# Two-level tap filter, ReLU linear attention and top-1 expert routing

A Trainium2 kernel in raw Bass, and a series of changes to it. Each change is traced through the code, then its result is given.

The kernel filters pairs of batch items on PE, normalises them, runs ReLU linear attention and scores eight experts, with `run_steps` overlapping the conv of the next pair, the attention of the current one, the projection of the previous one and the routing of an older one. Rows are placed into expert regions of `sorted_rows`, and `run_tiles` then multiplies tiles of 128 rows by their expert's weights and scatters the results. The qkv, projection and expert products split each operand into a rounded part and a remainder, prepared by ACT and DVE. PSUM banks b4 to b7 are reused several times per step. Engines are ordered by semaphores whose awaited counts follow from the step number: with B = 16, NP is 8 and steps run from -1 to 9.

## The inputs

The reference program's inputs, by name, type and shape:

~~~text
x: float32 [16, 750, 256]
L0_tok_h0: float32 [8]
L0_attn_qkv_weight: float32 [768, 256]
L0_attn_proj_weight: float32 [256, 256]
L0_attn_proj_bias: float32 [256]
L0_ffn_gate_w: float32 [8, 256]
L0_ffn_expert_w: float32 [8, 256, 256]
~~~

## The kernel

This version passes the check below. Parts that the changes do not touch are left out, as marked.

~~~python
from contextlib import ExitStack
import concourse.bass as bass
from concourse import mybir
F32 = mybir.dt.float32
F32R = mybir.dt.float32r
BF16 = mybir.dt.bfloat16
I32 = mybir.dt.int32
U32 = mybir.dt.uint32
ALU = mybir.AluOpType
ACT = mybir.ActivationFunctionType
AX_X = mybir.AxisListType.X
P = 128
C = 256
KC = C // P
TAPS = 8
GRP = 32
HD = 8
E = 8
EPS = 1e-5
DEN_EPS = 1e-15
TILES = 3072 // P + E - 1
REGION = 3072 + P
BIG = 1 << 20
RSTD, SHIFT, TOKEN = C, C + 1, C + 2
ROW = C + 3
RING = 8
WLEAD = RING - 1
CONSTS = {}
# ... lines 29 to 33 left out
NCONST = _at
def audio_tower(nc, x, h0, wqkvT, wprojT, bias, gateT, wexpT, const_c, tap_c, out):
    B, N, _ = x.shape
    NL1 = (N + TAPS - 1) // 2
    NT = (NL1 + TAPS - 1) // 2
    NJ = NT // GRP
    NP = B // 2
    TT = 2 * NT // P
    Q = 2 * NJ
    LEAD = 3 * (TAPS - 2)
    SPAN = 4 * (GRP - 1) + 3 * (TAPS - 1) + 1
    EXTRA = SPAN - P
    FIRST = P - EXTRA
    MID = 2 * (GRP - 1) + TAPS
    RANK = 448
    NG = C // GRP
    HPG = P // HD
# ... lines 51 to 54 left out
    NTOK = B * NT
    assert NTOK == 3072
    sorted_rows = nc.dram_tensor("sorted_rows", (E * REGION, ROW), F32, kind="Internal").ap()
    with ExitStack() as ctx:
        def sb(name, shape, dt=F32):
            return ctx.enter_context(nc.sbuf_tensor(name, shape, dt))
        def sem(name):
            return ctx.enter_context(nc.semaphore(name))
        def two(name, shape, dt=F32):
            return [sb(f"{name}{i}", shape, dt) for i in range(2)]
# ... lines 65 to 70 left out
        def const(name):
            return consts[:, CONSTS[name][0]:CONSTS[name][1]]
# ... lines 73 to 133 left out
        banks = [ctx.enter_context(nc.psum_tensor(f"bank{i}", [P, 2, 512], F32)) for i in range(2)]
# ... lines 135 to 137 left out
        b4, b5, b6, b7 = [ctx.enter_context(nc.psum_tensor(f"ps{i}", [P, 512], F32)) for i in range(4, 8)]
# ... lines 139 to 152 left out
        S = {n: sem(n) for n in names}
        block = ctx.enter_context(nc.Block())
        def run_steps(eng, step):
            step(-1, 1, 1, now=False, prev=False, old=False)
            step(0, 0, 1, prev=False, old=False)
            step(1, 1, 2, old=False)
            step(2, 0, 2)
            with eng.Fori(1, NP // 2 - 1) as i:
                step(i * 2 + 1, 1, i + 2)
                step(i * 2 + 2, 0, i + 2)
            step(NP - 1, 1, NP // 2 + 1, nxt=False)
            step(NP, 0, NP // 2 + 1, nxt=False, now=False)
            step(NP + 1, 1, NP // 2 + 2, nxt=False, now=False, prev=False)
        def run_tiles(eng, tile):
            for j in range(-3, RING):
                tile(j, j % RING, j // RING)
            with eng.Fori(1, (TILES - 3) // RING) as i:
                for u in range(RING):
                    tile(i * RING + u, u, i)
            for j in range((TILES - 3) // RING * RING, TILES):
                tile(j, j % RING, j // RING)
        fetched = [0]
        def fetch(eng, n, offsets, max_val):
            fetched[0] += 1
            regs = [eng.alloc_register(f"offset{fetched[0]}_{i}") for i in range(n)]
            eng.load(regs, offsets)
            return [eng.snap(r, donate=True, min_val=0, max_val=max_val) for r in regs]
        def there(k):
            return not isinstance(k, int) or 0 <= k < TILES
        @block.sync
        def _(sp):
            sp.dma_start(taps[:, :], tap_c).then_inc(S["taps_loaded"], 16)
            sp.dma_start(h0_bc[:, :], h0.rearrange("(a k) -> a k", a=1).to_broadcast([MID, TAPS])).then_inc(S["taps_loaded"], 16)
            def load(s, a):
                xs = xp[s]
                sp.dma_start(xb[a][:, 0:Q:NJ, :], xs[0:P, :, :]).then_inc(x_loaded[a], 16)
                for b in range(2):
                    sp.dma_start(xb[a][:, NJ * b + 1:NJ * (b + 1), :],
                                 xs[FIRST:N, b, :].rearrange("(j p) c -> p j c", p=P)).then_inc(x_loaded[a], 16)
# ... lines 192 to 197 left out
            sp.dma_start(wproj, wprojT.rearrange("(k p) o -> p k o", p=P)).then_inc(S["wproj_loaded"], 16)
            sp.dma_start(gate[:, :, :], gateT.rearrange("(k p) o -> p k o", p=P)).then_inc(S["wproj_loaded"], 16)
            sp.wait_ge(S["filt_levels"], 1)
            sp.dma_start(wexp, wexpT[0:P, :]).then_inc(S["wexp_loaded"], 16)
            sp.wait_ge(S["zero_ready"], 1)
            margins = sorted_rows.rearrange("(e r) c -> r e c", r=REGION)[0:P, :, :]
            sp.dma_start(margins, zero_row[:, :].rearrange("p (a c) -> p a c", a=1).to_broadcast([P, E, ROW])).then_inc(S["margin_stored"], 16)
            def step(s, a):
                sp.wait_ge(S["conv_done"], s + 2)
                load(s + 3, 1 - a)
            step(-1, 1)
            step(0, 0)
            sp.wait_ge(S["wexp_split"], 1)
            sp.dma_start(wexp, wexpT[P:, :]).then_inc(S["wexp_loaded"], 16)
            with sp.Fori(0, NP // 2 - 2) as i:
                step(i * 2 + 1, 1)
# ... lines 214 to 218 left out
            def load_rows(k0, tiles, read_before):
                starts_at = fetch(sp, tiles, r_off[0:1, bass.ds(k0, tiles)], (E - 1) * REGION + NTOK)
                for u in range(tiles):
                    if read_before:
                        sp.wait_ge(S["y_ready"], k0 + u - (RING - 1))
                    sp.dma_start(srow[u], sorted_rows[bass.ds(starts_at[u], P), :]).then_inc(srow_loaded[u], 16)
# ... lines 225 to 231 left out
        def _(pool):
            nc.gpsimd.memset(levels[:, :], 0.0).then_inc(S["levels_zero"], 1)
            nc.gpsimd.memset(warm_rows[:, :], 0.0).then_inc(S["warm_rows_zero"], 1)
            nc.gpsimd.memset(w_off[:, :], 0)
            nc.gpsimd.memset(r_off[:, :], 0)
# ... lines 237 to 249 left out
            pool.wait_ge(S["rank_consts"], 1)
            def step(s, a, turn, now=True, prev=True, nxt=True, old=True):
                n = 1 - a
                if isinstance(s, int) and s in (0, 1):
                    pool.wait_ge(S["wexp_loaded"], 16 * (s + 1))
                    own_channel = wexp.rearrange("p (e c) -> p e c", c=C)[:, :, s * P:(s + 1) * P]
                    nc.gpsimd.tensor_tensor(own_channel, own_channel, ident.rearrange("p (a c) -> p a c", a=1).to_broadcast([P, E, P]), ALU.add).then_inc(S["wexp_plus"], 1)
                if old:
                    pool.wait_ge(S["onehot_ready"], s - 1)
# ... lines 259 to 278 left out
                if nxt:
# ... lines 280 to 282 left out
                    for t in range(TT):
                        ins = nc.gpsimd.tensor_tensor(hb[n][:, t * C:(t + 1) * C], h[n][:, t * C:(t + 1) * C],
                                                      bias_bc[:, :], ALU.add)
                    ins.then_inc(S["hb_ready"], 1)
            run_steps(pool, step)
            def tile(j, u, turn):
                if there(j):
                    pool.wait_ge(S["y_ready"], j + 1)
                    pool.nop(nofuse=True)
                    pool.indirect_dma_start(out_rows, bass.IndirectOffsetOnAxis(ap=token[u][:, 0:1], axis=0),
                                            y[u], None, bounds_check=NTOK - 1, oob_is_err=False
                                            ).then_inc(y_stored[u], 16)
            run_tiles(pool, tile)
        @block.scalar
        def _(act):
            act.wait_ge(S["filt_ps"], 1)
            nc.scalar.activation(filt[:, :, :], b4[:, 0:3 * GRP].rearrange("p (m o) -> p m o", o=GRP), ACT.Copy).then_inc(S["filt_ready"], 1)
            for k in range(KC):
                act.wait_ge(S["wqkv_loaded"], 16 * KC)
                nc.scalar.activation(wqkv_hi[:, k, :], wqkv[k], ACT.Copy).then_inc(S["wqkv_hi_ready"], 1)
            def norm(dst, src, rstd, shift, ready):
                for t in range(TT):
                    nc.scalar.activation(dst[:, t, :], src(t), ACT.Identity, bias=shift(t), scale=rstd(t)).then_inc(S[ready], 1)
            def x2T_out(s, a):
                act.wait_ge(S["t2_done"], s - 1)
                nc.scalar.activation(x2T[a][:, :, :], tr_ps[:, :, 0:TT * P], ACT.Copy).then_inc(S["x2T_ready"], 1)
            def experts_hi(k):
                act.wait_ge(S["wexp_plus"], k + 1)
                nc.scalar.activation(wexp_hi[:, k, :], wexp, ACT.Copy).then_inc(S["wexp_hi_ready"], 1)
            def heads(ap):
                return ap.rearrange("p (g c) -> p g c", c=GRP)
            def step(s, a, turn, now=True, prev=True, nxt=True, old=True):
                n = 1 - a
                if nxt:
                    act.wait_ge(S["conv_done"], s + 2)
                    if prev:
                        act.wait_ge(S["hb_ready"], s)
                    if isinstance(s, int) and s == 0:
                        nc.scalar.activation(h[n][:, 0:2 * C], b6[:, :], ACT.Copy)
                        nc.scalar.activation(h[n][:, 2 * C:], first_tiles[2], ACT.Copy).then_inc(S["h_ready"], 1)
                    else:
                        nc.scalar.activation(h[n][:, :], conv_flat[:, 0:TT * C], ACT.Copy).then_inc(S["h_ready"], 1)
                if old and now:
                    x2T_out(s, a)
                if prev:
                    for m, bank in enumerate((b4, b5)):
                        act.wait_ge(S["at_done"], KC * (s - 1) + m + 1)
                        nc.scalar.activation(attT_hi[n][:, m, :], bank[:, 0:TT * P], ACT.Copy).then_inc(S["attT_hi_ready"], 1)
                if old and not now:
                    x2T_out(s, a)
                if nxt:
                    act.wait_ge(S["var1_ready"], s + 2)
                    nc.scalar.activation(std1[n][:, :], mv1[n][:, :, 1], ACT.Sqrt, bias=eps_t[:, 0:1]).then_inc(S["std1_ready"], 1)
                    act.wait_ge(S["shift1_ready"], s + 2)
                    norm(xn1[n], lambda t: h[n][:, t * C:(t + 1) * C], lambda t: rstd1[n][:, t:t + 1],
                         lambda t: shift1[n][:, t:t + 1], "xn1_ready")
                if isinstance(s, int) and s == 0:
                    act.wait_ge(S["wproj_loaded"], 32)
                    nc.scalar.activation(wproj_hi[:, :, :], wproj, ACT.Copy).then_inc(S["wproj_hi_ready"], 1)
                    experts_hi(0)
                if now:
                    act.wait_ge(S["kv_ones"], 4)
                    act.wait_ge(S["kv_done"], TT * s + 1)
                    nc.scalar.activation(kv[a][:, 0, :, 0:GRP], heads(b7[:, :]), ACT.Relu).then_inc(S["kv_ready"], 1)
                    act.wait_ge(S["kv_done"], TT * s + 2)
                    nc.scalar.activation(kv[a][0:64, 1, :, 0:GRP], heads(b4[0:64, :]), ACT.Relu)
                    nc.scalar.activation(kv[a][64:P, 2, :, 0:GRP], heads(b4[64:P, :]), ACT.Relu).then_inc(S["kv_ready"], 1)
                    act.wait_ge(S["kv_done"], TT * s + 3)
                    nc.scalar.activation(kv[a][:, 3, :, 0:GRP], heads(b5[:, :]), ACT.Relu).then_inc(S["kv_ready"], 1)
                    act.wait_ge(S["q_done"], KC * s + 1)
                    nc.scalar.activation(qT[a][:, 0, :], b6[:, 0:TT * P], ACT.Relu).then_inc(S["q0_ready"], 1)
                    act.wait_ge(S["q_done"], KC * s + 2)
                    nc.scalar.activation(qT[a][:, 1, :], b7[:, 0:TT * P], ACT.Relu).then_inc(S["q1_ready"], 1)
                if isinstance(s, int) and s == 1:
                    experts_hi(1)
                if nxt:
                    act.wait_ge(S["t1_done"], s + 2)
                    nc.scalar.activation(xT_hi[n][:, :, :], tr_ps[:, :, 0:TT * P], ACT.Copy).then_inc(S["xT_hi_ready"], 1)
                if prev:
                    act.wait_ge(S["var2_ready"], s)
                    nc.scalar.activation(std2[n][:, :], mv2[n][:, :, 1], ACT.Sqrt, bias=eps_t[:, 0:1]).then_inc(S["std2_ready"], 1)
                    act.wait_ge(S["shift2_ready"], s)
                    norm(xn2[n], lambda t: row[n][:, t, 0:C], lambda t: row[n][:, t, RSTD:RSTD + 1],
                         lambda t: row[n][:, t, SHIFT:SHIFT + 1], "xn2_ready")
            run_steps(act, step)
            def tile(j, u, turn):
                if there(j + 1):
                    v = (u + 1) % 4
                    act.wait_ge(S["st_done"], j + 2)
                    nc.scalar.activation(sT_hi[v], (b4, b5)[v % 2][:, 0:C].rearrange("p (k t) -> p k t", k=KC), ACT.Copy).then_inc(S["sT_hi_ready"], 1)
                if there(j + 3):
                    r, v = (u + 3) % RING, (u + 3) % 4
                    act.wait_ge(srow_loaded[r], 16 * (turn + 1 + (u + 3) // RING))
                    nc.scalar.activation(sxn[v], srow[r][:, 0:C], ACT.Identity, bias=srow[r][:, SHIFT:SHIFT + 1],
                                         scale=srow[r][:, RSTD:RSTD + 1]).then_inc(S["sxn_ready"], 1)
            run_tiles(act, tile)
        @block.vector
        def _(dve):
# ... lines 381 to 383 left out
            for k in range(TAPS):
                nc.vector.tensor_scalar(tap_terms[:, k, :], taps[:, :], float(k), h0_bc[:, k:k + 1], ALU.is_equal, ALU.mult).then_inc(S["filt_terms"], 1)
            dve.wait_ge(S["filt_terms"], TAPS)
            dve.wait_ge(S["levels_zero"], 1)
# ... lines 388 to 390 left out
            for k in range(KC):
                dve.wait_ge(S["wqkv_hi_ready"], k + 1)
                nc.vector.tensor_tensor(wqkv_lo[:, k, :], wqkv[k], wqkv_hi[:, k, :].bitcast(F32), ALU.subtract).then_inc(S["wqkv_split"], 1)
            def stats(src, st, cnt, done):
                for t in range(TT):
                    nc.vector.bn_stats(st[:, t, :], src(t)).then_inc(S[done], 1)
            def mean_var(st, mv, cnt, done, ready):
                dve.wait_ge(S[done], TT * cnt)
                dve.nop(nofuse=True)
                for t in range(TT):
                    ins = nc.vector.bn_aggr(mv[:, t, :], st[:, t, :])
                ins.then_inc(S[ready], 1)
            def rstd_shift(mv, std, rstd, shift, cnt, std_ready, rstd_ready, shift_ready):
                dve.wait_ge(S[std_ready], cnt)
                nc.vector.reciprocal(rstd, std[:, :]).then_inc(S[rstd_ready], 1)
                dve.wait_ge(S[rstd_ready], cnt)
                nc.vector.scalar_tensor_tensor(shift, mv[:, :, 0], -1.0, rstd, ALU.mult, ALU.mult).then_inc(S[shift_ready], 1)
            def choose(s, a):
                sc3 = b6[:, 0:TT * E].rearrange("p (t e) -> p t e", e=E)
                k3 = key[a][:, :].rearrange("p (t e) -> p t e", e=E)
                o3 = onehot[a][:, :].rearrange("p (t e) -> p t e", e=E)
                def spread(v):
                    return v[:, :].rearrange("p (t o) -> p t o", o=1).to_broadcast([P, TT, E])
                dve.wait_ge(S["score_done"], s - 1)
                nc.vector.tensor_reduce(smax[a][:, :], sc3, AX_X, ALU.max).then_inc(S["smax_ready"], 1)
                dve.wait_ge(S["smax_ready"], s - 1)
                nc.vector.tensor_tensor(k3, sc3, spread(smax[a]), ALU.is_equal).then_inc(S["eq_ready"], 1)
                dve.wait_ge(S["eq_ready"], s - 1)
                nc.vector.tensor_tensor(key[a][:, :], key[a][:, :], const("tie"), ALU.mult).then_inc(S["key_ready"], 1)
                dve.wait_ge(S["key_ready"], s - 1)
                nc.vector.tensor_reduce(kmax[a][:, :], k3, AX_X, ALU.max).then_inc(S["kmax_ready"], 1)
                dve.wait_ge(S["kmax_ready"], s - 1)
                nc.vector.tensor_tensor(o3, k3, spread(kmax[a]), ALU.is_equal).then_inc(S["onehot_ready"], 1)
            def places(s, a):
                dve.wait_ge(S["rank_done"], s - 1)
                nc.vector.tensor_tensor(place[a][:, :], conv_ps[:, 1, RANK:RANK + TT * E], onehot[a][:, :], ALU.mult).then_inc(S["place_ready"], 1)
                dve.wait_ge(S["place_ready"], s - 1)
                nc.vector.tensor_reduce(pos_sum[a][:, :], place[a][:, :].rearrange("p (t e) -> p t e", e=E), AX_X, ALU.add).then_inc(S["pos_summed"], 1)
                dve.wait_ge(S["pos_summed"], s - 1)
                nc.vector.tensor_copy(pos[a][:, :], pos_sum[a][:, :]).then_inc(S["pos_ready"], 1)
            def step(s, a, turn, now=True, prev=True, nxt=True, old=True):
# ... lines 432 to 436 left out
                if prev:
                    for m, bank in enumerate((b4, b5)):
                        dve.wait_ge(S["attT_hi_ready"], KC * (s - 1) + m + 1)
                        nc.vector.tensor_tensor(attT_lo[n][:, m, :], bank[:, 0:TT * P], attT_hi[n][:, m, :].bitcast(F32), ALU.subtract).then_inc(S["attT_lo_ready"], 1)
                if nxt:
                    rstd_shift(mv1[n], std1[n], rstd1[n][:, :], shift1[n][:, :], s + 2, "std1_ready", "rstd1_ready", "shift1_ready")
                if old and now:
                    choose(s, a)
                if isinstance(s, int) and s == 0:
                    dve.wait_ge(S["wproj_hi_ready"], 1)
                    nc.vector.tensor_tensor(wproj_lo[:, :, :], wproj, wproj_hi[:, :, :].bitcast(F32), ALU.subtract).then_inc(S["wproj_split"], 1)
                if isinstance(s, int) and s in (0, 2):
                    k = s // 2
                    dve.wait_ge(S["wexp_hi_ready"], k + 1)
                    nc.vector.tensor_tensor(wexp_lo[:, k, :], wexp, wexp_hi[:, k, :].bitcast(F32), ALU.subtract).then_inc(S["wexp_split"], 1)
                if now:
                    dve.wait_ge(S["vk_done"], s + 1)
                    vk = b6[:, 0:4 * (GRP + 1)].rearrange("p (i e) -> p i e", e=GRP + 1)
                    bd_all = bd[a][:, :, :, :].rearrange("p b m e -> p (b m) e")
                    for i in range(4):
                        nc.vector.tensor_tensor(bd_all[:, i, 0:P].rearrange("p (g e) -> p g e", e=GRP),
                                                vk[:, i:i + 1, 0:GRP].to_broadcast([P, P // GRP, GRP]),
                                                mask[:, 0:P].rearrange("p (g e) -> p g e", e=GRP), ALU.mult)
                    nc.vector.tensor_tensor(bd_all[:, :, P:], mask[:, P:].rearrange("p (a e) -> p a e", a=1).to_broadcast([P, 4, HPG]),
                                            vk[:, :, GRP:].to_broadcast([P, 4, HPG]), ALU.mult).then_inc(S["bd_ready"], 1)
                if old and now:
                    places(s, a)
                if prev:
                    dve.wait_ge(S["hb_ready"], s)
                    if not (isinstance(s, int) and s < 3):
                        dve.wait_ge(scattered[n], 16 * TT * (turn - 2))
                    dve.wait_ge(S["proj_done"], 2 * s - 1)
                    nc.vector.tensor_tensor(row[n][:, 0:2, 0:C], b4[:, :].rearrange("p (t c) -> p t c", c=C),
                                            hb[n][:, 0:2 * C].rearrange("p (t c) -> p t c", c=C), ALU.add).then_inc(S["h2_ready"], 1)
                    dve.wait_ge(S["proj_done"], 2 * s)
                    nc.vector.tensor_tensor(row[n][:, 2, 0:C], b5[:, 0:C], hb[n][:, 2 * C:3 * C], ALU.add).then_inc(S["h2_ready"], 1)
                    dve.wait_ge(S["h2_ready"], 2 * s)
                    stats(lambda t: row[n][:, t, 0:C], stats2[n], s, "stats2_done")
                if prev:
                    mean_var(stats2[n], mv2[n], s, "stats2_done", "var2_ready")
                if nxt:
                    dve.wait_ge(S["xT_hi_ready"], s + 2)
                    nc.vector.tensor_tensor(xT_lo[n][:, :, :], tr_ps[:, :, 0:TT * P], xT_hi[n][:, :, :].bitcast(F32), ALU.subtract).then_inc(S["xT_lo_ready"], 1)
                if prev:
                    rstd_shift(mv2[n], std2[n], row[n][:, :, RSTD], row[n][:, :, SHIFT], s, "std2_ready", "rstd2_ready", "shift2_ready")
                if old and not now:
                    choose(s, a)
                    places(s, a)
                if now:
                    nds = [bank[:, 0:KC * (P + HPG)].rearrange("p (m e) -> p m e", e=P + HPG) for bank in (b7, b4, b5)]
                    for t, nd in enumerate(nds):
                        dve.wait_ge(S["vkq_done"], TT * s + t + 1)
                        nc.vector.tensor_scalar_add(den[a][:, t, :].rearrange("p (m e) -> p m e", e=HPG), nd[:, :, P:], DEN_EPS).then_inc(S["den_copied"], 1)
                    for t in range(TT):
                        dve.wait_ge(S["den_copied"], TT * s + t + 1)
                        nc.vector.reciprocal(rden[a][:, t, :], den[a][:, t, :]).then_inc(S["rden_ready"], 1)
                    for t, nd in enumerate(nds):
                        dve.wait_ge(S["rden_ready"], TT * s + t + 1)
                        for m in range(KC):
                            ins = nc.vector.tensor_tensor(
                                att[a][:, t, m * P:(m + 1) * P].rearrange("p (g e) -> p g e", e=HD),
                                nd[:, m, 0:P].rearrange("p (g e) -> p g e", e=HD),
                                rden[a][:, t, m * HPG:(m + 1) * HPG].rearrange("p (g o) -> p g o", o=1).to_broadcast([P, HPG, HD]),
                                ALU.mult)
                        ins.then_inc(S["att_ready"], 1)
            run_steps(dve, step)
            steps = [0]
            def link(ins):
                steps[0] += 1
                ins.then_inc(S["plan_step"], 1)
                dve.wait_ge(S["plan_step"], steps[0])
            def over(v, n, m):
                return v.rearrange("p (a m) -> p a m", a=1).to_broadcast([P, n, m])
            def each(v, n, m):
                return v.rearrange("p (n a) -> p n a", a=1).to_broadcast([P, n, m])
            F = NTOK // P
# ... lines 513 to 533 left out
            nc.vector.tensor_scalar(w_off[:, WLEAD:WLEAD + TILES], expert[:, :], float(E - 1), float(C), ALU.min, ALU.mult)
            nc.vector.tensor_scalar(skip[:, :], twice[:, :], const("lane"), float(BIG), ALU.is_gt, ALU.mult).then_inc(S["plan_ready"], 1)
            dve.wait_ge(S["plan_ready"], 1)
            def tile(j, u, turn):
                if there(j + 1):
                    v = (u + 1) % 4
                    dve.wait_ge(S["sT_hi_ready"], j + 2)
                    nc.vector.tensor_tensor(sT_lo[v], (b4, b5)[v % 2][:, 0:C].rearrange("p (k t) -> p k t", k=KC),
                                            sT_hi[v].bitcast(F32), ALU.subtract).then_inc(S["sT_lo_ready"], 1)
                if there(j):
                    if not (isinstance(j, int) and j < RING):
                        dve.wait_ge(y_stored[u], 16 * turn)
                    nc.vector.tensor_tensor(token[u][:, :], srow[u][:, TOKEN:TOKEN + 1], skip[:, bass.ds(j, 1)], ALU.add)
                    dve.wait_ge(S["expert_done"], j + 1)
                    nc.vector.tensor_tensor(y[u], (b6, b7)[u % 2][:, 0:C], srow[u][:, 0:C], ALU.add).then_inc(S["y_ready"], 1)
            run_tiles(dve, tile)
        @block.tensor
        def _(pe):
# ... lines 552 to 554 left out
            nc.tensor.matmul(b4[:, GRP:2 * GRP], levels[:, 0:P], second[:, :], start=True, stop=True)
            nc.tensor.matmul(b4[:, 2 * GRP:3 * GRP], levels[:, P:2 * P], second[:, :], start=True, stop=True).then_inc(S["filt_ps"], 1)
            pe.wait_ge(S["filt_ready"], 1)
            def conv(a, x_count, tiles):
                pe.wait_ge(x_loaded[a], x_count)
                def rows(q, further):
                    t, g = divmod(q, 4)
                    inner = 0 < q % NJ < NJ - 1
                    return nc.tensor.matmul(tiles[t][GRP * g:GRP * (g + 1), :],
                                            filt[:, 2 if further else 0 if q % NJ == 0 else 1, :],
                                            xb[a][:, q + 1 if further else q, :], start=not further,
                                            stop=further or not inner, tile_position=(0, GRP * g))
                for q, further in [(0, 0), (1, 0), (2, 0), (3, 0), (4, 0), (1, 1), (2, 1), (3, 1), (4, 1), (5, 0),
                                   (6, 0), (7, 0), (8, 0), (9, 0), (10, 0), (11, 0), (8, 1), (9, 1), (10, 1), (7, 1)]:
                    ins = rows(q, bool(further))
                ins.then_inc(S["conv_done"], 1)
            def flip(dst, src, s_ready, base):
                for t in range(TT):
                    pe.wait_ge(S[s_ready], base + t + 1)
                    for m in range(KC):
                        ins = nc.tensor.transpose(dst(m)[:, t * P:(t + 1) * P], src[:, t, m * P:(m + 1) * P], ident)
                return ins
            def split_product(o, lhsT, rhs):
                terms = [(l, r, k) for k in range(KC) for l, r in ((0, 0), (0, 1), (1, 0))]
                for i, (l, r, k) in enumerate(terms):
                    ins = nc.tensor.matmul(o, lhsT[l](k), rhs[r](k), start=i == 0, stop=i == len(terms) - 1)
                return ins
            def warm_up(n):
                for _ in range(n):
                    nc.tensor.matmul(b5[:, :], warm_rows[:, 0:P], warm_rows[:, :], start=True, stop=True)
            def second_norm_flip(s, a):
                flip(lambda m: tr_ps[:, m, :], xn2[a], "xn2_ready", TT * (s - 2)).then_inc(S["t2_done"], 1)
            def scores(s, a):
                pe.wait_ge(S["x2T_ready"], s - 1)
                for t in range(TT):
                    for k in range(KC):
                        ins = nc.tensor.matmul(b6[:, t * E:(t + 1) * E], x2T[a][:, k, t * P:(t + 1) * P], gate[:, k, :],
                                               start=k == 0, stop=k == KC - 1)
                ins.then_inc(S["score_done"], 1)
            def keys_values(s, a, t, bank):
                split_product(bank[:, :], [lambda k, x=x: x[:, k, t * P:(t + 1) * P] for x in (xT_hi[a], xT_lo[a])],
                              [lambda k, w=w: w[:, k, C:] for w in (wqkv_hi, wqkv_lo)]).then_inc(S["kv_done"], 1)
            def ranks(s, a):
                pe.wait_ge(S["onehot_ready"], s - 1)
                if not (isinstance(s, int) and s < 3):
                    pe.wait_ge(S["seen_ready"], s - 2)
                o = conv_ps[:, 1, RANK:RANK + TT * E]
                nc.tensor.matmul(o, before[:, :], onehot[a][:, :], start=True, stop=False)
                nc.tensor.matmul(o.rearrange("p (t e) -> p t e", e=E), ones[:, :],
                                 seen[a][:, :].rearrange("p (t e) -> p t e", t=1).to_broadcast([P, TT, E]), start=False, stop=False)
                nc.tensor.matmul(o[:, E:].rearrange("p (t e) -> p t e", e=E), ones[:, :],
                                 onehot[a][:, 0:E].rearrange("p (t e) -> p t e", t=1).to_broadcast([P, TT - 1, E]), start=False, stop=False)
                nc.tensor.matmul(o[:, 2 * E:], ones[:, :], onehot[a][:, E:2 * E], start=False, stop=True).then_inc(S["rank_done"], 1)
            def step(s, a, turn, now=True, prev=True, nxt=True, old=True):
                n = 1 - a
                if isinstance(s, int) and s == -1:
                    conv(0, 48, conv_tiles)
                    conv(1, 48, first_tiles)
                    pe.wait_ge(S["const_loaded"], 32)
                    pe.wait_ge(S["rank_consts"], 1)
                    warm_up(3)
                elif isinstance(s, int) and s == 0:
                    pe.wait_ge(S["h_ready"], 2)
                elif nxt:
                    pe.wait_ge(S["h_ready"], s + 1)
                    if not (isinstance(s, int) and s < 3):
                        pe.wait_ge(S["place_ready"], s - 2)
                    conv(n, 48 * turn, conv_tiles)
                if old and now:
                    pe.wait_ge(S["xT_lo_ready"], s + 1)
                    second_norm_flip(s, a)
                if now:
                    if isinstance(s, int) and s == 0:
                        pe.wait_ge(S["wqkv_split"], KC)
                    pe.wait_ge(S["xT_lo_ready"], s + 1)
                    if prev:
                        pe.wait_ge(S["att_ready"], TT * (s - 1) + 1)
                    keys_values(s, a, 0, b7)
                if prev:
                    pe.wait_ge(S["att_ready"], TT * s)
                    for m, bank in enumerate((b4, b5)):
                        for t in range(TT):
                            ins = nc.tensor.transpose(bank[:, t * P:(t + 1) * P], att[n][:, t, m * P:(m + 1) * P], ident)
                        ins.then_inc(S["at_done"], 1)
                if old and not now:
                    second_norm_flip(s, a)
                if now:
                    if old:
                        scores(s, a)
                    for t, bank in enumerate((b4, b5)):
                        if prev:
                            pe.wait_ge(S["attT_lo_ready"], KC * (s - 1) + t + 1)
                        keys_values(s, a, t + 1, bank)
                    for m, bank in enumerate((b6, b7)):
                        if m == 0 and old:
                            pe.wait_ge(S["eq_ready"], s - 1)
                        if m == 1:
                            pe.wait_ge(S["kv_ready"], TT * s + 1)
                        split_product(bank[:, 0:TT * P], [lambda k, w=w: w[:, k, m * P:(m + 1) * P] for w in (wqkv_hi, wqkv_lo)],
                                      [lambda k, x=x: x[:, k, :] for x in (xT_hi[a], xT_lo[a])]).then_inc(S["q_done"], 1)
                    pe.wait_ge(S["kv_ready"], TT * s + TT)
                    pe.wait_ge(S["q0_ready"], s + 1)
                    for b in range(2):
                        for m in range(KC):
                            i = KC * b + m
                            for k, seg in enumerate(((0, 1), (3, 2))[b]):
                                for g in range(4):
                                    ins = nc.tensor.matmul(b6[GRP * g:GRP * (g + 1), i * (GRP + 1):(i + 1) * (GRP + 1)],
                                                           kv[a][:, seg, 4 * m + g, 0:GRP], kv[a][:, seg, NG + 4 * m + g, :],
                                                           start=k == 0, stop=k == 1, tile_position=(0, GRP * g))
                    ins.then_inc(S["vk_done"], 1)
                elif old and not prev:
                    scores(s, a)
# ... lines 668 to 671 left out
                if prev:
                    if isinstance(s, int) and s == 1:
                        pe.wait_ge(S["wproj_split"], 1)
                    pe.wait_ge(S["attT_lo_ready"], KC * s)
                    for t in range(TT):
# ... lines 677 to 679 left out
                        if t > 0:
                            ins.then_inc(S["proj_done"], 1)
                if old and not now:
                    if prev:
                        scores(s, a)
                    ranks(s, a)
                    if prev:
                        warm_up(8)
                if nxt:
                    flip(lambda m: tr_ps[:, m, :], xn1[n], "xn1_ready", TT * (s + 1)).then_inc(S["t1_done"], 1)
                if isinstance(s, int) and s == -1:
                    warm_up(8)
                if now:
                    pe.wait_ge(S["bd_ready"], s + 1)
                    pe.wait_ge(S["q1_ready"], s + 1)
                    for t, bank in enumerate((b7, b4, b5)):
                        if prev and t > 0:
                            pe.wait_ge(S["h2_ready"], 2 * (s - 1) + t)
                        for m in range(KC):
                            o = bank[:, m * (P + HPG):(m + 1) * (P + HPG)]
                            if t == 1:
# ... lines 701 to 703 left out
                            else:
                                ins = nc.tensor.matmul(o, qT[a][:, m, t * P:(t + 1) * P], bd[a][:, t // 2, m, :],
                                                       start=True, stop=True)
                        ins.then_inc(S["vkq_done"], 1)
            run_steps(pe, step)
            last = (NP - 1) % 2
            nc.tensor.matmul(b7[:, 0:E], ones[:, :], seen[last][:, :], start=True, stop=False)
            for t in range(TT):
                ins = nc.tensor.matmul(b7[:, 0:E], ones[:, :], onehot[last][:, t * E:(t + 1) * E], start=False, stop=t == TT - 1)
            ins.then_inc(S["total_done"], 1)
            pe.wait_ge(S["plan_ready"], 1)
            pe.wait_ge(S["wexp_split"], KC)
            warm_up(7)
            offsets = [None] * (RING - 1) + fetch(pe, 1, w_off[0:1, WLEAD:WLEAD + 1], (E - 1) * C)
            def tile(j, u, turn):
                if there(j + 2):
                    v = (u + 2) % 4
                    pe.wait_ge(S["sxn_ready"], j + 3)
                    if not (isinstance(j, int) and j < 0):
                        pe.wait_ge(S["sT_lo_ready"], j + 1)
                    for m in range(KC):
                        ins = nc.tensor.transpose((b4, b5)[v % 2][:, m * P:(m + 1) * P], sxn[v][:, m * P:(m + 1) * P], ident)
                    ins.then_inc(S["st_done"], 1)
                if there(j + 1):
                    if u == 0:
                        offsets[:] = fetch(pe, RING, w_off[0:1, bass.ds(WLEAD + 1 + j, RING)], (E - 1) * C)
                    v = (u + 1) % 4
                    off = offsets[u]
                    if not (isinstance(j, int) and j < 1):
                        pe.wait_ge(S["y_ready"], j)
                    pe.wait_ge(S["sT_lo_ready"], j + 2)
                    split_product((b6, b7)[v % 2][:, 0:C], [lambda k, x=x: x[:, k, :] for x in (sT_hi[v], sT_lo[v])],
                                  [lambda k, x=x: x[:, k, bass.ds(off, C)] for x in (wexp_hi, wexp_lo)]).then_inc(S["expert_done"], 1)
            run_tiles(pe, tile)
_INS = ['x', 'L0_tok_h0', 'L0_attn_qkv_weight', 'L0_attn_proj_weight', 'L0_attn_proj_bias', 'L0_ffn_gate_w', 'L0_ffn_expert_w']
_OUTS = [((16, 192, 256), 'float32')]
def kernel(**inputs):
# ... lines 741 to 758 left out
    columns = {
        "ident": lane == _np.arange(P),
        "mask": _np.concatenate([lane // HD == _np.arange(P) // HD, lane // HD == _np.arange(P // HD)], axis=1),
        "tie": _np.tile(_np.arange(E, 0, -1), 3),
# ... lines 763 to 779 left out
    for name, a in put.items():
        a = _np.ascontiguousarray(a)
        arrays[f"in_{name}_dram"] = a
        args.append(nc.dram_tensor(f"in_{name}_dram", a.shape, _mybir.dt.from_np(a.dtype), kind="ExternalInput").ap())
    for i, (shape, dtype) in enumerate(_OUTS):
        dt = _mybir.dt.from_np(_np.dtype(dtype))
        args.append(nc.dram_tensor(f"out_{i}_dram", shape, dt, kind="ExternalOutput").ap())
# ... lines 787 to 790 left out
~~~

## The check

Each version is built for the chip and then run in the instruction-level simulator with its race detector on. The run must end, and the outputs must be finite and agree with the reference within bounds. A version can fail by a data race (a PSUM bank conflict among them), a semaphore race, a deadlock, NaN or inf, wrong values, a read of memory that it has not written, or a refusal by the build. The simulator fills memory that was never written with NaN and refuses most reads of bytes that still belong to an earlier tile.

## Change 1, to the kernel above

~~~diff
--- before.py
+++ after.py
@@ -581,7 +581,7 @@
                 return ins
             def warm_up(n):
                 for _ in range(n):
-                    nc.tensor.matmul(b5[:, :], warm_rows[:, 0:P], warm_rows[:, :], start=True, stop=True)
+                    nc.tensor.matmul(b6[:, :], warm_rows[:, 0:P], warm_rows[:, :], start=True, stop=True)
             def second_norm_flip(s, a):
                 flip(lambda m: tr_ps[:, m, :], xn2[a], "xn2_ready", TT * (s - 2)).then_inc(S["t2_done"], 1)
             def scores(s, a):
@@ -612,7 +612,6 @@
                     conv(1, 48, first_tiles)
                     pe.wait_ge(S["const_loaded"], 32)
                     pe.wait_ge(S["rank_consts"], 1)
-                    warm_up(3)
                 elif isinstance(s, int) and s == 0:
                     pe.wait_ge(S["h_ready"], 2)
                 elif nxt:
@@ -625,6 +624,7 @@
                     second_norm_flip(s, a)
                 if now:
                     if isinstance(s, int) and s == 0:
+                        warm_up(9)
                         pe.wait_ge(S["wqkv_split"], KC)
                     pe.wait_ge(S["xT_lo_ready"], s + 1)
                     if prev:
@@ -687,8 +687,6 @@
                         warm_up(8)
                 if nxt:
                     flip(lambda m: tr_ps[:, m, :], xn1[n], "xn1_ready", TT * (s + 1)).then_inc(S["t1_done"], 1)
-                if isinstance(s, int) and s == -1:
-                    warm_up(8)
                 if now:
                     pe.wait_ge(S["bd_ready"], s + 1)
                     pe.wait_ge(S["q1_ready"], s + 1)
~~~

The change makes warm_up write b6 instead of b5, drops the eleven warm-up matmuls of step -1, and issues nine in step 0 ahead of the wait on wqkv_split. Two things are to be checked: whether every read of the convolution output in b6 is over before warm_up(9) writes there, and whether choose has finished with the scores in b6 before warm_up(8) overwrites them.

In step 0 ACT reads the convolution with `nc.scalar.activation(h[n][:, 0:2 * C], b6[:, :], ACT.Copy)`; the next copy, of `first_tiles[2]`, raises `h_ready`. Step -1 raised it once, so this makes 2. The Trainium skill's page "PSUM — Partial Sum Buffer" calls ScalarE's queue strict FIFO, so 2 covers both copies. PE passes `pe.wait_ge(S["h_ready"], 2)` at the head of step 0, ahead of `warm_up(9)`. The groups between `conv(1, 48, first_tiles)` and that wait are gone, so the tiles stay whole until they are copied.

`choose` runs once in each of steps 2 to 9, so step s leaves `onehot_ready` at s - 1. It reads the scores in b6 twice, for the maximum and the first `ALU.is_equal`; its waits on `smax_ready` and `eq_ready` put both before the comparison that raises `onehot_ready`. In step 8 `warm_up(8)` follows `ranks(s, a)`, which waits for 7, that step's own count. `warm_up(7)` follows the `ranks` of step 9, which waits for 8. Every warm-up meets a bank whose contents have been used.

Verdict: it passes the check.

Result: the version passed the check.

## Change 2, to the kernel above

~~~diff
--- before.py
+++ after.py
@@ -405,6 +405,22 @@
                 nc.vector.reciprocal(rstd, std[:, :]).then_inc(S[rstd_ready], 1)
                 dve.wait_ge(S[rstd_ready], cnt)
                 nc.vector.scalar_tensor_tensor(shift, mv[:, :, 0], -1.0, rstd, ALU.mult, ALU.mult).then_inc(S[shift_ready], 1)
+            def divide(s, a):
+                nds = [bank[:, 0:KC * (P + HPG)].rearrange("p (m e) -> p m e", e=P + HPG) for bank in (b7, b4, b5)]
+                for t, nd in enumerate(nds):
+                    dve.wait_ge(S["vkq_done"], TT * s + t + 1)
+                    nc.vector.tensor_scalar_add(den[a][:, t, :].rearrange("p (m e) -> p m e", e=HPG), nd[:, :, P:], DEN_EPS).then_inc(S["den_copied"], 1)
+                for t in range(TT):
+                    dve.wait_ge(S["den_copied"], TT * s + t + 1)
+                    nc.vector.reciprocal(rden[a][:, t, :], den[a][:, t, :]).then_inc(S["rden_ready"], 1)
+                for t, nd in enumerate(nds):
+                    dve.wait_ge(S["rden_ready"], TT * s + t + 1)
+                    ins = nc.vector.tensor_tensor(
+                        att[a][:, t, :].rearrange("p (m g e) -> p m g e", m=KC, e=HD),
+                        nd[:, :, 0:P].rearrange("p m (g e) -> p m g e", e=HD),
+                        rden[a][:, t, :].rearrange("p (m g o) -> p m g o", m=KC, o=1).to_broadcast([P, KC, HPG, HD]),
+                        ALU.mult)
+                    ins.then_inc(S["att_ready"], 1)
             def choose(s, a):
                 sc3 = b6[:, 0:TT * E].rearrange("p (t e) -> p t e", e=E)
                 k3 = key[a][:, :].rearrange("p (t e) -> p t e", e=E)
@@ -453,10 +469,9 @@
                     dve.wait_ge(S["vk_done"], s + 1)
                     vk = b6[:, 0:4 * (GRP + 1)].rearrange("p (i e) -> p i e", e=GRP + 1)
                     bd_all = bd[a][:, :, :, :].rearrange("p b m e -> p (b m) e")
-                    for i in range(4):
-                        nc.vector.tensor_tensor(bd_all[:, i, 0:P].rearrange("p (g e) -> p g e", e=GRP),
-                                                vk[:, i:i + 1, 0:GRP].to_broadcast([P, P // GRP, GRP]),
-                                                mask[:, 0:P].rearrange("p (g e) -> p g e", e=GRP), ALU.mult)
+                    nc.vector.tensor_tensor(bd_all[:, :, 0:P].rearrange("p i (g e) -> p i g e", e=GRP),
+                                            vk[:, :, 0:GRP].rearrange("p i (a e) -> p i a e", a=1).to_broadcast([P, 4, P // GRP, GRP]),
+                                            mask[:, 0:P].rearrange("p (a g e) -> p a g e", a=1, e=GRP).to_broadcast([P, 4, P // GRP, GRP]), ALU.mult)
                     nc.vector.tensor_tensor(bd_all[:, :, P:], mask[:, P:].rearrange("p (a e) -> p a e", a=1).to_broadcast([P, 4, HPG]),
                                             vk[:, :, GRP:].to_broadcast([P, 4, HPG]), ALU.mult).then_inc(S["bd_ready"], 1)
                 if old and now:
@@ -472,6 +487,8 @@
                     nc.vector.tensor_tensor(row[n][:, 2, 0:C], b5[:, 0:C], hb[n][:, 2 * C:3 * C], ALU.add).then_inc(S["h2_ready"], 1)
                     dve.wait_ge(S["h2_ready"], 2 * s)
                     stats(lambda t: row[n][:, t, 0:C], stats2[n], s, "stats2_done")
+                if now and not nxt:
+                    divide(s, a)
                 if prev:
                     mean_var(stats2[n], mv2[n], s, "stats2_done", "var2_ready")
                 if nxt:
@@ -482,23 +499,8 @@
                 if old and not now:
                     choose(s, a)
                     places(s, a)
-                if now:
-                    nds = [bank[:, 0:KC * (P + HPG)].rearrange("p (m e) -> p m e", e=P + HPG) for bank in (b7, b4, b5)]
-                    for t, nd in enumerate(nds):
-                        dve.wait_ge(S["vkq_done"], TT * s + t + 1)
-                        nc.vector.tensor_scalar_add(den[a][:, t, :].rearrange("p (m e) -> p m e", e=HPG), nd[:, :, P:], DEN_EPS).then_inc(S["den_copied"], 1)
-                    for t in range(TT):
-                        dve.wait_ge(S["den_copied"], TT * s + t + 1)
-                        nc.vector.reciprocal(rden[a][:, t, :], den[a][:, t, :]).then_inc(S["rden_ready"], 1)
-                    for t, nd in enumerate(nds):
-                        dve.wait_ge(S["rden_ready"], TT * s + t + 1)
-                        for m in range(KC):
-                            ins = nc.vector.tensor_tensor(
-                                att[a][:, t, m * P:(m + 1) * P].rearrange("p (g e) -> p g e", e=HD),
-                                nd[:, m, 0:P].rearrange("p (g e) -> p g e", e=HD),
-                                rden[a][:, t, m * HPG:(m + 1) * HPG].rearrange("p (g o) -> p g o", o=1).to_broadcast([P, HPG, HD]),
-                                ALU.mult)
-                        ins.then_inc(S["att_ready"], 1)
+                if now and nxt:
+                    divide(s, a)
             run_steps(dve, step)
             steps = [0]
             def link(ins):
@@ -631,6 +633,8 @@
                         pe.wait_ge(S["att_ready"], TT * (s - 1) + 1)
                     keys_values(s, a, 0, b7)
                 if prev:
+                    if not now:
+                        warm_up(8)
                     pe.wait_ge(S["att_ready"], TT * s)
                     for m, bank in enumerate((b4, b5)):
                         for t in range(TT):
~~~

The change moves the attention division into divide, placed earlier when now holds without nxt, merges several products into wider instructions, and adds warm_up(8) before the att_ready wait of step NP. Two things are to be checked: whether everything that vkq_done of step NP - 1 needs precedes the moved divide, and whether divide has finished reading b5 before the added warm_up(8) writes it.

NP is 8, so the earlier `divide` serves step 7. PE's products there wait for `bd_ready` 8, `q1_ready` 8 and, for b4 and b5, `h2_ready` 13 and 14. DVE raises `bd_ready` and both `h2_ready` counts above `if now and not nxt:`. ACT raises `q1_ready` ahead of its waits on `var2_ready` and `shift2_ready`, which DVE now raises behind `divide`. The move closes no circle.

The third group of products of step 7 goes to b5 and raises `vkq_done` to 24. In step 8 `nxt` and `now` are false, so PE goes straight to `if prev:`, where `warm_up(8)` stands above `pe.wait_ge(S["att_ready"], TT * s)`. DVE's `divide` starts on b5 only at `vkq_done` 24: `tensor_scalar_add` reads the denominators, the multiplication later reads the numerators, and `att_ready` reaches 24 after that. PE awaits this count behind its eight matmuls, each writing all 512 columns of b5.

So the denominator read and those writes use one bank unordered. The Trainium skill's PSUM page calls a simultaneous PE write and VectorE read of a bank and quadrant a collision; the zeros also destroy the products.

Verdict: it fails with a data race.

Result: the version failed with a data race.

~~~text
PsumBankConflict: PSUM bank conflict (core 0): DVE READ(ps5) and the earlier PE WRITE(ps5) both use PSUM bank 5, partitions 0-31, and nothing orders them: the earlier instruction is PE instruction #1054 and engine DVE is only synchronized with PE instructions through #1046. Two engines may not access one 2048-byte PSUM bank within the same 32-partition quadrant at the same time, reads included and whether or not their bytes overlap (here partitions 0-127 on PE and 0-127 on DVE): the bank is one single-ported RAM per partition and the hardware does not arbitrate. On trn2 the NEFF runs to completion and NRT reports TRAINIUM_NC_ERROR_TYPE_PSUM_COLLISION (NRT_EXEC_COMPLETED_WITH_ERR, code 1004), a colliding read can return corrupted data and a colliding Activation or DVE write is mostly dropped; measured for every pairing of a PE write, an Activation read or write and a DVE read or write in one block, clean across quadrants and across banks. Order the two with a semaphore wait, or put them on different banks. (neuron-cc's scheduler fences such pairs, in a pass concourse does not run; Tile serializes the accesses to each PSUM bank.)
[cut]
~~~

## Change 3, to the kernel above

~~~diff
--- before.py
+++ after.py
@@ -620,25 +620,21 @@
                     if not (isinstance(s, int) and s < 3):
                         pe.wait_ge(S["place_ready"], s - 2)
                     conv(n, 48 * turn, conv_tiles)
-                if old and now:
-                    pe.wait_ge(S["xT_lo_ready"], s + 1)
-                    second_norm_flip(s, a)
-                if now:
-                    if isinstance(s, int) and s == 0:
-                        pe.wait_ge(S["wqkv_split"], KC)
-                    pe.wait_ge(S["xT_lo_ready"], s + 1)
-                    if prev:
-                        pe.wait_ge(S["att_ready"], TT * (s - 1) + 1)
-                    keys_values(s, a, 0, b7)
+                if old:
+                    if now:
+                        pe.wait_ge(S["xT_lo_ready"], s + 1)
+                    flip(lambda m: tr_ps[:, m, :], xn2[a], "xn2_ready", TT * (s - 2)).then_inc(S["t2_done"], 1)
                 if prev:
                     pe.wait_ge(S["att_ready"], TT * s)
                     for m, bank in enumerate((b4, b5)):
                         for t in range(TT):
                             ins = nc.tensor.transpose(bank[:, t * P:(t + 1) * P], att[n][:, t, m * P:(m + 1) * P], ident)
                         ins.then_inc(S["at_done"], 1)
-                if old and not now:
-                    second_norm_flip(s, a)
                 if now:
+                    if isinstance(s, int) and s == 0:
+                        pe.wait_ge(S["wqkv_split"], KC)
+                    pe.wait_ge(S["xT_lo_ready"], s + 1)
+                    keys_values(s, a, 0, b7)
                     if old:
                         scores(s, a)
                     for t, bank in enumerate((b4, b5)):
~~~

The change puts the flip of xn2 ahead of the att transposes in every step with old, and moves the first keys_values into b7 behind those transposes. Two things are to be checked: whether tr_ps has been fully read before the flip in steps without now, which wait on no xT_lo_ready, and whether b7's previous attention products are read before keys_values overwrites them.

Only steps 8 and 9 have `old` without `now`. Step 7 has no `nxt`, so its last write to `tr_ps` is its flip of `xn2`. ACT's `x2T_out` reads that and raises `x2T_ready` to 6; PE's `scores` in step 7 waits for s - 1 = 6, ahead of step 8's flip. The older flip of `xn1`, from step 6, is covered too: PE awaited `xT_lo_ready` 8 in step 7. Before step 9's flip, `scores` in step 8 waits for `x2T_ready` 7, the read of step 8's flip. Step 8's flip itself needs `xn2_ready` up to 21, and ACT raises three in each of steps 1 to 7, so it need not wait for step 8's transposes.

In b7 the attention products of step s - 1 are read by DVE's denominator and multiplication for t = 0, and the latter raises `att_ready` to 3(s - 1) + 1. PE now waits for `TT * s` = 3s before the transposes, and `keys_values(s, a, 0, b7)` comes behind them. The larger count includes the smaller. Step 0 has no earlier attention products, so both reorderings hold.

Verdict: it passes the check.

Result: the version passed the check.

## Change 4, on top of change 3

~~~diff
--- before.py
+++ after.py
@@ -581,7 +581,7 @@
                 return ins
             def warm_up(n):
                 for _ in range(n):
-                    nc.tensor.matmul(b5[:, :], warm_rows[:, 0:P], warm_rows[:, :], start=True, stop=True)
+                    nc.tensor.matmul(b6[:, :], warm_rows[:, 0:P], warm_rows[:, :], start=True, stop=True)
             def second_norm_flip(s, a):
                 flip(lambda m: tr_ps[:, m, :], xn2[a], "xn2_ready", TT * (s - 2)).then_inc(S["t2_done"], 1)
             def scores(s, a):
@@ -612,7 +612,6 @@
                     conv(1, 48, first_tiles)
                     pe.wait_ge(S["const_loaded"], 32)
                     pe.wait_ge(S["rank_consts"], 1)
-                    warm_up(3)
                 elif isinstance(s, int) and s == 0:
                     pe.wait_ge(S["h_ready"], 2)
                 elif nxt:
@@ -683,8 +682,6 @@
                         warm_up(8)
                 if nxt:
                     flip(lambda m: tr_ps[:, m, :], xn1[n], "xn1_ready", TT * (s + 1)).then_inc(S["t1_done"], 1)
-                if isinstance(s, int) and s == -1:
-                    warm_up(8)
                 if now:
                     pe.wait_ge(S["bd_ready"], s + 1)
                     pe.wait_ge(S["q1_ready"], s + 1)
~~~

The change makes warm_up write b6 instead of b5 and drops both groups of warm-up matmuls in step -1. Two things are to be checked: whether choose in step NP has finished reading the scores in b6 before warm_up(8) writes there, and whether the last choose has finished with b6 before the warm_up(7) that precedes run_tiles.

In step 8 PE issues `scores(s, a)`, then `ranks(s, a)`, then `warm_up(8)`. On DVE `choose` reads those scores in b6 for `smax` and for the first `ALU.is_equal`, waits for `smax_ready` 7 and `eq_ready` 7 in turn, and only later raises `onehot_ready`. The first `choose` is in step 2, so step 8 brings the count to 7. `ranks` opens with `pe.wait_ge(S["onehot_ready"], s - 1)`, which is 7, so both reads are over when the warm-up is issued.

Step 9 writes new scores to b6 behind those zeros. The Trainium skill's page "TensorE: Matmul & The Clock Gate" says that matmuls complete in program order, so `score_done` 8 stands for the scores. The last `choose` reads them and raises `onehot_ready` to 8, and `ranks` in step 9 waits for 8. PE then also waits for `plan_ready` 1, which DVE raises after `run_steps`. `warm_up(7)` follows that wait. In step -1 no warm-up is left that could write over `first_tiles` in b6, and the expert products later begin with `start=True`.

Verdict: it passes the check.

Result: the version passed the check.

## Change 5, to the kernel above

~~~diff
--- before.py
+++ after.py
@@ -405,6 +405,22 @@
                 nc.vector.reciprocal(rstd, std[:, :]).then_inc(S[rstd_ready], 1)
                 dve.wait_ge(S[rstd_ready], cnt)
                 nc.vector.scalar_tensor_tensor(shift, mv[:, :, 0], -1.0, rstd, ALU.mult, ALU.mult).then_inc(S[shift_ready], 1)
+            def divide(s, a):
+                nds = [bank[:, 0:KC * (P + HPG)].rearrange("p (m e) -> p m e", e=P + HPG) for bank in (b7, b4, b5)]
+                for t, nd in enumerate(nds):
+                    dve.wait_ge(S["vkq_done"], TT * s + t + 1)
+                    nc.vector.tensor_scalar_add(den[a][:, t, :].rearrange("p (m e) -> p m e", e=HPG), nd[:, :, P:], DEN_EPS).then_inc(S["den_copied"], 1)
+                for t in range(TT):
+                    dve.wait_ge(S["den_copied"], TT * s + t + 1)
+                    nc.vector.reciprocal(rden[a][:, t, :], den[a][:, t, :]).then_inc(S["rden_ready"], 1)
+                for t, nd in enumerate(nds):
+                    dve.wait_ge(S["rden_ready"], TT * s + t + 1)
+                    ins = nc.vector.tensor_tensor(
+                        att[a][:, t, :].rearrange("p (m g e) -> p m g e", m=KC, e=HD),
+                        nd[:, :, 0:P].rearrange("p m (g e) -> p m g e", e=HD),
+                        rden[a][:, t, :].rearrange("p (m g o) -> p m g o", m=KC, o=1).to_broadcast([P, KC, HPG, HD]),
+                        ALU.mult)
+                    ins.then_inc(S["att_ready"], 1)
             def choose(s, a):
                 sc3 = b6[:, 0:TT * E].rearrange("p (t e) -> p t e", e=E)
                 k3 = key[a][:, :].rearrange("p (t e) -> p t e", e=E)
@@ -453,10 +469,9 @@
                     dve.wait_ge(S["vk_done"], s + 1)
                     vk = b6[:, 0:4 * (GRP + 1)].rearrange("p (i e) -> p i e", e=GRP + 1)
                     bd_all = bd[a][:, :, :, :].rearrange("p b m e -> p (b m) e")
-                    for i in range(4):
-                        nc.vector.tensor_tensor(bd_all[:, i, 0:P].rearrange("p (g e) -> p g e", e=GRP),
-                                                vk[:, i:i + 1, 0:GRP].to_broadcast([P, P // GRP, GRP]),
-                                                mask[:, 0:P].rearrange("p (g e) -> p g e", e=GRP), ALU.mult)
+                    nc.vector.tensor_tensor(bd_all[:, :, 0:P].rearrange("p i (g e) -> p i g e", e=GRP),
+                                            vk[:, :, 0:GRP].rearrange("p i (a e) -> p i a e", a=1).to_broadcast([P, 4, P // GRP, GRP]),
+                                            mask[:, 0:P].rearrange("p (a g e) -> p a g e", a=1, e=GRP).to_broadcast([P, 4, P // GRP, GRP]), ALU.mult)
                     nc.vector.tensor_tensor(bd_all[:, :, P:], mask[:, P:].rearrange("p (a e) -> p a e", a=1).to_broadcast([P, 4, HPG]),
                                             vk[:, :, GRP:].to_broadcast([P, 4, HPG]), ALU.mult).then_inc(S["bd_ready"], 1)
                 if old and now:
@@ -480,7 +495,6 @@
                 if prev:
                     rstd_shift(mv2[n], std2[n], row[n][:, :, RSTD], row[n][:, :, SHIFT], s, "std2_ready", "rstd2_ready", "shift2_ready")
                 if old and not now:
-                    choose(s, a)
                     places(s, a)
                 if now:
                     nds = [bank[:, 0:KC * (P + HPG)].rearrange("p (m e) -> p m e", e=P + HPG) for bank in (b7, b4, b5)]
@@ -499,6 +513,12 @@
                                 rden[a][:, t, m * HPG:(m + 1) * HPG].rearrange("p (g o) -> p g o", o=1).to_broadcast([P, HPG, HD]),
                                 ALU.mult)
                         ins.then_inc(S["att_ready"], 1)
+                if isinstance(s, int) and s == 0:
+                    dve.wait_ge(S["wproj_hi_ready"], 1)
+                    nc.vector.tensor_tensor(wproj_lo[:, :, :], wproj, wproj_hi[:, :, :].bitcast(F32), ALU.subtract).then_inc(S["wproj_split"], 1)
+                if isinstance(s, int) and s in (0, 1):
+                    dve.wait_ge(S["wexp_hi_ready"], s + 1)
+                    nc.vector.tensor_tensor(wexp_lo[:, s, :], wexp, wexp_hi[:, s, :].bitcast(F32), ALU.subtract).then_inc(S["wexp_split"], 1)
             run_steps(dve, step)
             steps = [0]
             def link(ins):
@@ -579,9 +599,9 @@
                 for i, (l, r, k) in enumerate(terms):
                     ins = nc.tensor.matmul(o, lhsT[l](k), rhs[r](k), start=i == 0, stop=i == len(terms) - 1)
                 return ins
-            def warm_up(n):
+            def warm_up(n, bank=b5):
                 for _ in range(n):
-                    nc.tensor.matmul(b5[:, :], warm_rows[:, 0:P], warm_rows[:, :], start=True, stop=True)
+                    nc.tensor.matmul(bank[:, :], warm_rows[:, 0:P], warm_rows[:, :], start=True, stop=True)
             def second_norm_flip(s, a):
                 flip(lambda m: tr_ps[:, m, :], xn2[a], "xn2_ready", TT * (s - 2)).then_inc(S["t2_done"], 1)
             def scores(s, a):
@@ -631,6 +651,8 @@
                         pe.wait_ge(S["att_ready"], TT * (s - 1) + 1)
                     keys_values(s, a, 0, b7)
                 if prev:
+                    if not now:
+                        warm_up(9, b6)
                     pe.wait_ge(S["att_ready"], TT * s)
                     for m, bank in enumerate((b4, b5)):
                         for t in range(TT):
~~~

The change merges the bd products, defines divide, drops choose from steps without now, repeats the wproj_lo and wexp_lo subtractions at step ends, and adds warm_up(9, b6) in step NP. Two things are to be checked: whether onehot_ready reaches the counts that ranks awaits in steps NP and NP + 1, and whether wexp_split rises only after the last read of each wexp half.

`choose` is now called only under `if old and now:`, in steps 2 to 7, so `onehot_ready` stops at 6. `ranks` in step 8 waits for 7, and DVE's `places` there waits for `rank_done` 7, which that `ranks` must raise: PE and DVE would stop. That fault lies in step 8; another is reached in step 0.

In step 0 the subtraction that was already there reads `wexp` after `wexp_hi_ready` 1, writes `wexp_lo[:, 0, :]` and raises `wexp_split` to 1. SP holds `sp.wait_ge(S["wexp_split"], 1)` directly before the load of `wexpT[P:, :]` into the same `wexp`, so this count releases the load. At the end of step 0 DVE subtracts from `wexp` again for s = 0. Its only wait is `wexp_hi_ready` 1, met by ACT's copy of the first half, which goes back to `wexp_loaded` 16; the second load brings 32.

So `wexp_split` rises before the last read of half 0, and that read of `wexp` is unordered against the DMA's write: a data race. On a chip the first half's rounded weights could be subtracted from the second half.

Verdict: it fails with a data race.

Result: the version failed with a data race.

~~~text
RaceCondition: Single-core race (core 0)
READ(stage) without proper synchronization with prior op WRITE(stage) that updates wexp_loaded to 32, but this READ only waited on wexp_loaded >= 16. The prior op is SDMA packets on HWDGE queue of SP (qSPDynamicHW) engines 0,1,2,3,4,5,6,7,8,9,10,11,12,13,14,15 (#22 on engine 0).
Prior Instruction I-79 :  SP DMACopy wait:S[wexp_split]>=1 out=[dt.float32@stage_set:[[2048, 128], [1, 2048]]] in=[dt.float32@in_wexpT_dram_set+262144:[[2048, 128], [1, 2048]]] queue=qSPDynamicHW mode=Copy oob_is_err=True cce_op=AluOpType.bypass single_packet=False ant_dge_precooked=True  update:S[wexp_loaded]+=16
[cut]
~~~
